# A change to a kernel

A Trainium2 kernel in Tile for eight cores. Each change is traced through the code before it is run; then its result is given, and at the end why.

## The inputs

From the reference program:

~~~python
kernel_name = 'mk_xattn_ffn_d2_seqx_r4_e722a4'
~~~

The reference program's inputs, by name, type and shape, before any split over the cores:

~~~text
x: bfloat16 [4, 512, 512]
ctx_1024: bfloat16 [4, 512, 256]
fside_BxSx2_0: bfloat16 [4, 512, 2]
L0_xattn_Wq: bfloat16 [128, 256]
L0_xattn_bq: bfloat16 [128]
L0_xattn_Wk: bfloat16 [128, 256]
L0_xattn_bk: bfloat16 [128]
L0_ffn_router_weight: bfloat16 [512]
L0_ffn_router_bias: bfloat16 [1]
L0_ffn_w1: bfloat16 [512, 2048]
L0_ffn_b1: bfloat16 [2048]
L0_ffn_w2: bfloat16 [2048, 512]
L0_ffn_b2: bfloat16 [512]
L1_xattn_Wq: bfloat16 [512, 512]
L1_xattn_Wkv: bfloat16 [256, 1024]
L1_xattn_Wout: bfloat16 [512, 512]
L1_xattn_bout: bfloat16 [512]
L1_ffn_weight: bfloat16 [512, 512]
L1_ffn_bias: bfloat16 [512]
~~~

## The kernel

This version passes the check below.

~~~python
import numpy as np
import concourse.bass as bass
from concourse import mybir
from concourse.libnrt import PhysicalAddress, get_dma_mask_from_physical, logical_to_physical_core_id
A = mybir.AluOpType
F = mybir.ActivationFunctionType
AX = mybir.AxisListType
BF = mybir.dt.bfloat16
F32 = mybir.dt.float32
EPS = 1e-5
MAGIC = 12582912.0
def input_shard_spec():
    return {
        "x": (("core_a", "core_b"), "hbm", None),
        "ctx_1024": (("core_a", "core_b"), None, None),
        "fside_BxSx2_0": (("core_a", "core_b"), None, None),
    }
def route_to_rank0(arm, rank):
    base = arm.logical - arm.logical % 8
    dst = logical_to_physical_core_id(base, arm.node_id_4, trn_type="TRN2")
    src = logical_to_physical_core_id(base + rank, arm.node_id_4, trn_type="TRN2")
    return PhysicalAddress.from_phys(dst, node_id=arm.node_id_4), get_dma_mask_from_physical(src, dst)
def kernel(tc, ins, outs):
    nc = tc.nc
    out = outs[0]
    x_in = ins["x"][0]
    ctx_in = ins["ctx_1024"][0]
    pos_in = ins["fside_BxSx2_0"][0]
    bf_np = mybir.dt.np(BF)
    ident_np = np.eye(128, dtype=np.float32).astype(bf_np)
    freqs = 10000.0 ** (-np.arange(4, dtype=np.float64) / 4.0) / (2.0 * np.pi)
    f8 = np.repeat(freqs, 2)
    sgn = np.tile(np.array([-1.0, 1.0]), 4)
    cst = np.zeros((128, 36), np.float32)
    cst[:, 0:16] = np.tile(f8 * sgn, 2)[None]
    cst[:, 16:32] = np.tile(f8, 2)[None]
    for i in range(4):
        cst[:, 32 + i] = (np.arange(128) // 16) % 4 == i
    ident_d = nc.inline_tensor(ident_np, name="ident_c")
    cst_d = nc.inline_tensor(cst, name="cst_c")
    pid = nc.vector.partition_id()
    ENG = mybir.EngineType
    with (
        tc.sbuf_pool(name="sb", bufs=1) as sb,
        tc.sbuf_pool(name="wk", bufs=2) as wk,
        tc.sbuf_pool(name="pt", bufs=3) as ptp,
        tc.psum_pool(name="lg", bufs=2) as lgp,
        tc.psum_pool(name="mm", bufs=3) as mmp,
        tc.psum_pool(name="avp", bufs=1) as avp,
    ):
        def mm_ps(dt=F32):
            return mmp.tile([128, 512] if dt == F32 else [128, 1024], dt, name="mm")
        def lg_ps():
            return lgp.tile([128, 1024], F32, name="lg")
        def vcopy(d, s):
            nc.vector.tensor_copy(d, s)
        def acopy(d, s):
            nc.scalar.copy(d, s)
        cstt = sb.tile([128, 36], F32, name="cstt")
        pos = sb.tile([128, 4, 2], BF, name="pos")
        ident = sb.tile([128, 128], BF, name="ident")
        ctx_sb = sb.tile([128, 4, 256], BF, name="ctx_sb")
        wqk = sb.tile([128, 2, 256], BF, name="wqk")
        bqk = sb.tile([128, 2], BF, name="bqk")
        x_sb = sb.tile([128, 2, 512], BF, name="x_sb")
        wkv = sb.tile([128, 2, 1024], BF, name="wkv")
        w1 = sb.tile([128, 4, 2048], BF, name="w1")
        b1r = sb.tile([16, 128], BF, name="b1r")
        bc = sb.tile([128, 4, 512], BF, name="bc")
        rb = sb.tile([128, 1], BF, name="rb")
        w2 = sb.tile([128, 16, 512], BF, name="w2")
        wq1 = sb.tile([128, 4, 512], BF, name="wq1")
        wl = sb.tile([128, 4, 512], BF, name="wl")
        wout = sb.tile([128, 4, 512], BF, name="wout")
        every = [sb.tile([128, 2, 8, 256], BF, name=f"every{t}") for t in range(2)]
        mine = [sb.tile([128, 512], BF, name=f"mine{t}") for t in range(2)]
        ov = out.rearrange("b (h t p) d -> p t (b h) d", h=2, t=2)
        with (tc.collective(replica_groups=[list(range(8))], shared_outs=[every[0][:], every[1][:]], sems=4) as cc,
              tc.manual_schedule(engines={ENG.PE, ENG.Activation, ENG.SP, ENG.DVE, ENG.Pool})):
            nc.sync.dma_start(out=ctx_sb[:], in_=ctx_in.rearrange("(k p) c -> p k c", p=128))
            nc.scalar.dma_start(out=ident[:], in_=ident_d[:, :])
            nc.scalar.dma_start(out=wqk[:, 1, :], in_=ins["L0_xattn_Wk"][:, :])
            nc.sync.dma_start(out=wqk[:, 0, :], in_=ins["L0_xattn_Wq"][:, :])
            nc.scalar.dma_start(out=pos[:], in_=pos_in.rearrange("(k p) c -> p k c", p=128))
            nc.scalar.dma_start(out=cstt[:], in_=cst_d[:, :])
            nc.scalar.preload_act_table(F.Exp)
            nc.gpsimd.dma_start(out=bqk[:, 1:2], in_=ins["L0_xattn_bk"][:].unsqueeze(1))
            nc.gpsimd.dma_start(out=bqk[:, 0:1], in_=ins["L0_xattn_bq"][:].unsqueeze(1))
            nc.sync.dma_start(out=wkv[:, :, 512:1024], in_=ins["L1_xattn_Wkv"].rearrange("(k p) c -> p k c", p=128)[:, :, 512:1024])
            nc.sync.dma_start(out=x_sb[:], in_=x_in.rearrange("(t p) d -> p t d", p=128))
            nc.sync.dma_start(out=wkv[:, :, 0:512], in_=ins["L1_xattn_Wkv"].rearrange("(k p) c -> p k c", p=128)[:, :, 0:512])
            nc.gpsimd.dma_start(out=b1r[:], in_=ins["L0_ffn_b1"].rearrange("(j p) -> j p", p=128))
            nc.gpsimd.dma_start(out=rb[:], in_=ins["L0_ffn_router_bias"][:].partition_broadcast(128))
            nc.gpsimd.dma_start(out=bc[:, 3, :], in_=ins["L0_ffn_router_weight"][:].partition_broadcast(128))
            for k in range(4):
                nc.sync.dma_start(out=w1[:, k, :], in_=ins["L0_ffn_w1"][k * 128:(k + 1) * 128, :])
            nc.sync.dma_start(out=bc[:, 0, :], in_=ins["L0_ffn_b2"][:].partition_broadcast(128))
            for k in range(4):
                nc.sync.dma_start(out=w2[:, 4 * k:4 * k + 4, :], in_=ins["L0_ffn_w2"][k * 512:(k + 1) * 512, :].rearrange("(k p) c -> p k c", p=128))
            nc.sync.dma_start(out=wq1[:], in_=ins["L1_xattn_Wq"].rearrange("(k p) c -> p k c", p=128))
            nc.sync.dma_start(out=bc[:, 1, :], in_=ins["L1_xattn_bout"][:].partition_broadcast(128))
            nc.sync.dma_start(out=wl[:], in_=ins["L1_ffn_weight"].rearrange("(k p) c -> p k c", p=128))
            nc.sync.dma_start(out=wout[:], in_=ins["L1_xattn_Wout"].rearrange("(k p) c -> p k c", p=128))
            nc.sync.dma_start(out=bc[:, 2, :], in_=ins["L1_ffn_bias"][:].partition_broadcast(128))
            neghalf = sb.tile([128, 1], F32, name="neghalf")
            nc.vector.memset(neghalf[:], -0.5)
            ones_f = sb.tile([128, 128], F32, name="ones_f")
            nc.vector.memset(ones_f[:], 1.0 / (512.0 * 512.0))
            vp = sb.tile([128, 4, 32, 18], BF, name="vp")
            nc.gpsimd.memset(vp[:, :, :, 16:18], 1.0)
            def transpose_to(ps, srcs, o=0):
                for i, s in enumerate(srcs):
                    nc.tensor.transpose(ps[:, o + i * 128:o + (i + 1) * 128], s, ident[:])
            def ln_st(pieces, tag):
                n = len(pieces)
                st = wk.tile([128, n, 6], F32, name="st_" + tag)
                for i, s in enumerate(pieces):
                    nc.vector.bn_stats(st[:, i, :], s)
                return st, tag
            def ln_ag(st, tag):
                mv = wk.tile([128, 2], F32, name="mv_" + tag)
                rs = wk.tile([128, 1], F32, name="rs_" + tag)
                nm = wk.tile([128, 1], F32, name="nm_" + tag)
                nc.vector.bn_aggr(mv[:], st[:])
                nc.vector.tensor_scalar_add(mv[:, 1:2], mv[:, 1:2], EPS)
                nc.gpsimd.tensor_tensor(rs[:], mv[:, 1:2], neghalf[:], op=A.pow)
                return mv, rs, nm
            def ln_s(pieces, tag):
                return ln_ag(*ln_st(pieces, tag))
            def ln_f(mv, rs, nm):
                nc.vector.tensor_scalar(nm[:], mv[:, 0:1], rs[:], -1.0, op0=A.mult, op1=A.mult)
                return rs, nm
            def ln_a(pieces, tag):
                return ln_f(*ln_s(pieces, tag))
            def ln_h(src, rs, nm, h, act=True):
                nc.vector.tensor_scalar(h[:, 0:256], src[:, 0:256], rs[:], nm[:], op0=A.mult, op1=A.add)
                if act:
                    nc.scalar.activation(h[:, 256:512], src[:, 256:512], F.Identity, bias=nm[:], scale=rs[:])
                else:
                    nc.vector.tensor_scalar(h[:, 256:512], src[:, 256:512], rs[:], nm[:], op0=A.mult, op1=A.add)
            def ln_t(h, hT, act=True):
                hTf = hT.rearrange("p a b -> p (a b)")
                if not act:
                    ps = mm_ps(BF)
                    transpose_to(ps, [h[:, i * 128:(i + 1) * 128] for i in range(4)])
                    vcopy(hTf, ps[:, 0:512])
                    return
                for o in range(2):
                    ps = mm_ps(BF)
                    transpose_to(ps, [h[:, (2 * o + i) * 128:(2 * o + i + 1) * 128] for i in range(2)])
                    (acopy if o else vcopy)(hTf[:, 256 * o:256 * o + 256], ps[:, 0:256])
            def ln_b(src, rs, nm, h, hT, act=True):
                ln_h(src, rs, nm, h, act)
                ln_t(h, hT, act)
            ctxT = sb.tile([128, 2, 512], BF, name="ctxT")
            wqkT = sb.tile([128, 4, 128], BF, name="wqkT")
            for j in range(2):
                ps = mm_ps(BF)
                transpose_to(ps, [ctx_sb[:, k, j * 128:(j + 1) * 128] for k in range(4)])
                (vcopy if j == 0 else acopy)(ctxT[:, j, :], ps[:, 0:512])
            wps = mm_ps(BF)
            transpose_to(wps, [wqk[:, 1, j * 128:(j + 1) * 128] for j in range(2)])
            vcopy(wqkT[:, 2:4, :].rearrange("p a b -> p (a b)"), wps[:, 0:256])
            posf = sb.tile([128, 4, 2], F32, name="posf")
            ang = sb.tile([128, 4, 2, 16], F32, name="ang")
            kk = sb.tile([128, 4, 2, 16], F32, name="kk")
            sc = sb.tile([128, 4, 2, 16], BF, name="sc")
            scq = sb.tile([128, 2, 2, 16], BF, name="scq")
            bqkf = sb.tile([128, 2], F32, name="bqkf")
            nc.vector.tensor_copy(bqkf[:], bqk[:])
            h0 = sb.tile([128, 2, 512], BF, name="h0")
            h0T = sb.tile([128, 2, 4, 128], BF, name="h0T")
            qkT = sb.tile([128, 2, 512], BF, name="qkT")
            for i in (1, 0):
                ps = mm_ps()
                for j in range(2):
                    nc.tensor.matmul(ps[:], lhsT=wqkT[:, 2 * i + j, :], rhs=ctxT[:, j, :], start=j == 0, stop=j == 1)
                if i == 1:
                    nc.vector.tensor_scalar(qkT[:, i, :], ps[:], bqkf[:, i:i + 1], None, op0=A.add)
                    wps = mm_ps(BF)
                    transpose_to(wps, [wqk[:, 0, j * 128:(j + 1) * 128] for j in range(2)])
                    acopy(wqkT[:, 0:2, :].rearrange("p a b -> p (a b)"), wps[:, 0:256])
                else:
                    nc.scalar.activation(qkT[:, i, :], ps[:], F.Identity, bias=bqkf[:, i:i + 1])
            kraw = sb.tile([128, 4, 512], BF, name="kraw")
            kro = sb.tile([128, 4, 512], BF, name="kro")
            ksw = sb.tile([128, 4, 512], BF, name="ksw")
            kr = sb.tile([128, 4, 512], BF, name="kr")
            def kv_mm(ps, k, v):
                for j in range(2):
                    nc.tensor.matmul(ps, lhsT=ctxT[:, j, k * 128:(k + 1) * 128], rhs=wkv[:, j, 512 * v:512 * v + 512], start=j == 0, stop=j == 1)
            def v_ev(ps, k, eng):
                (vcopy if eng else acopy)(vp[:, k, :, 0:16], ps.rearrange("p (h e) -> p h e", h=32))
            def k_ev(ps, k):
                nc.scalar.copy(kraw[:, k, :], ps)
            def rope(eng, dst, sw, src, cs):
                n = src.shape[1]
                eng[0].tensor_tensor(dst, src, cs[:, 0, :].unsqueeze(1).to_broadcast([128, n, 16]), op=A.mult)
                s4 = src.rearrange("p h (a b) -> p h a b", b=2)
                w4 = sw.rearrange("p h (a b) -> p h a b", b=2)
                c4 = cs[:, 1, :].rearrange("p (a b) -> p a b", b=2)
                for b in range(2):
                    eng[1].tensor_tensor(w4[:, :, :, b], s4[:, :, :, 1 - b], c4[:, :, b].unsqueeze(1).to_broadcast([128, n, 8]), op=A.mult)
            def k_rope(k):
                v = lambda a: a.rearrange("p (h e) -> p h e", h=32)
                rope((nc.vector, nc.gpsimd), v(kro[:, k, :]), v(ksw[:, k, :]), v(kraw[:, k, :]), sc[:, k])
                nc.vector.tensor_tensor(kro[:, k, :], kro[:, k, :], ksw[:, k, :], op=A.add)
            def k_T(k, eng):
                ps = mm_ps(BF)
                transpose_to(ps, [kro[:, k, c * 128:(c + 1) * 128] for c in range(4)])
                (vcopy if eng else acopy)(kr[:, :, k * 128:(k + 1) * 128], ps[:, 0:512].rearrange("p (c n) -> p c n", c=4))
            attT = sb.tile([128, 4, 512], BF, name="attT")
            en = [lg_ps() for _ in range(2)]
            eps_ = [en[m // 2][:, 512 * (m % 2):512 * (m % 2) + 512] for m in range(4)]
            v0 = mm_ps()
            kv_mm(v0[:], 0, 1)
            en.append(None)
            for m in range(4):
                nc.tensor.matmul(eps_[m], lhsT=qkT[:, 0, m * 128:(m + 1) * 128], rhs=qkT[:, 1, :], start=True, stop=True)
            ats = [sb.tile([128, 512], BF, name=f"at{m}") for m in range(4)]
            nms = [wk.tile([128, 1], F32, name=f"nm{m}") for m in range(4)]
            sms = [wk.tile([128, 1], F32, name=f"sm{m}") for m in range(4)]
            xps = [None, None]
            atp = [None] * 4
            def at_max(m):
                nc.vector.tensor_reduce(nms[m][:], eps_[m], axis=AX.X, op=A.max, negate=True)
            def at_exp(m):
                nc.scalar.activation(ats[m][:], eps_[m], F.Exp, bias=nms[m][:], accum_out=sms[m][:])
            def at_norm(m):
                nc.vector.reciprocal(sms[m][:], sms[m][:])
                nc.vector.tensor_scalar_mul(ats[m][:], ats[m][:], sms[m][:])
            def at_T(m):
                atp[m] = mm_ps(BF)
                transpose_to(atp[m], [ats[m][:, n * 128:(n + 1) * 128] for n in range(4)])
            def at_copy(m, eng):
                (vcopy if eng else acopy)(attT[:, :, m * 128:(m + 1) * 128], atp[m][:, 0:512].rearrange("p (a b) -> p a b", a=4))
            def h0_apply(t):
                nc.vector.tensor_scalar(h0[:, t, :], x_sb[:, t, :], l0[t][1][:], l0[t][2][:], op0=A.mult, op1=A.add)
            def h0_T(t):
                ps = mm_ps(BF)
                transpose_to(ps, [h0[:, t, i * 128:(i + 1) * 128] for i in range(4)])
                acopy(h0T[:, t].rearrange("p a b -> p (a b)"), ps[:, 0:512])
            def x1_id(t):
                xps[t] = avp.tile([128, 512], F32, name="av") if t == 0 else mm_ps()
                nc.tensor.matmul(xps[t][:], lhsT=ident[:], rhs=x_sb[:, t, :], start=True, stop=False, skip_group_check=True)
            def x1_mm(m, t):
                for n in range(4):
                    nc.tensor.matmul(xps[t][:, m * 128:(m + 1) * 128], lhsT=h0T[:, t, n, :], rhs=attT[:, n, m * 128:(m + 1) * 128],
                                     start=False, stop=n == 3, skip_group_check=True)
            b1c = sb.tile([128, 16], F32, name="b1c")
            l0 = [ln_s([x_sb[:, t, :]], "l0") for t in range(2)]
            nc.gpsimd.tensor_copy(posf[:], pos[:])
            for s in range(2):
                nc.gpsimd.tensor_tensor(
                    ang[:, :, s].rearrange("p c (a b) -> p c a b", a=2),
                    cstt[:, 16 - 16 * s:32 - 16 * s].rearrange("p (a b) -> p a b", a=2).unsqueeze(1).to_broadcast([128, 4, 2, 8]),
                    posf[:].unsqueeze(3).to_broadcast([128, 4, 2, 8]), op=A.mult)
            nc.gpsimd.tensor_scalar(ang[:, :, 0, :], ang[:, :, 0, :], 0.25, None, op0=A.add)
            nc.gpsimd.tensor_scalar(kk[:], ang[:], MAGIC, -MAGIC, op0=A.add, op1=A.add)
            nc.gpsimd.tensor_tensor(ang[:], ang[:], kk[:], op=A.subtract)
            at_max(0)
            ln_f(*l0[0])
            h0_apply(0)
            v_ev(v0[:], 0, 0)
            at_exp(0)
            at_max(1)
            h0_T(0)
            at_exp(1)
            bps = mm_ps(BF)
            nc.tensor.transpose(bps[:, 0:16], b1r[:], ident[0:16, 0:16])
            at_norm(0)
            at_max(2)
            at_norm(1)
            x1_id(0)
            at_T(0)
            at_exp(2)
            vps = lg_ps()
            for i in range(2):
                kv_mm(vps[:, 512 * i:512 * i + 512], 1 + i, 1)
            at_max(3)
            nc.vector.tensor_copy(b1c[:], bps[:, 0:16])
            at_copy(0, 0)
            at_T(1)
            at_copy(1, 1)
            ln_f(*l0[1])
            at_exp(3)
            v_ev(vps[:, 0:512], 1, 0)
            h0_apply(1)
            at_norm(2)
            x1_mm(0, 0)
            at_T(2)
            at_copy(2, 0)
            h0_T(1)
            x1_mm(1, 0)
            at_norm(3)
            at_T(3)
            at_copy(3, 1)
            v_ev(vps[:, 512:1024], 2, 0)
            x1_mm(2, 0)
            x1_id(1)
            x1_mm(0, 1)
            x1_mm(1, 1)
            x1_mm(3, 0)
            x1_mm(2, 1)
            x1_mm(3, 1)
            nc.scalar.activation(sc[:], ang[:], F.Sin, scale=2.0 * np.pi * 0.9999998)
            nc.scalar.preload_act_table(F.Gelu_apprx_tanh)
            h1 = sb.tile([128, 2, 512], BF, name="h1")
            h1T = sb.tile([128, 2, 4, 128], BF, name="h1T")
            s1 = sb.tile([128, 2, 512], F32, name="s1")
            sig = sb.tile([128, 2], F32, name="sig")
            st1 = [ln_st([xps[t][:, 0:256], xps[t][:, 256:512]], "l1") for t in range(1)]
            l1 = [ln_ag(*st1[0])]
            st1.append(ln_st([xps[1][:, 0:256], xps[1][:, 256:512]], "l1"))
            kps = lg_ps()
            for i in range(2):
                kv_mm(kps[:, 512 * i:512 * i + 512], i, 0)
            ln_f(*l1[0])
            ln_b(xps[0][:], l1[0][1], l1[0][2], h1[:, 0, :], h1T[:, 0])
            l1.append(ln_ag(*st1[1]))
            k_ev(kps[:, 0:512], 0)
            k_ev(kps[:, 512:1024], 1)
            nc.vector.tensor_copy(scq[:], sc[:, bass.ds((pid & 1) * 2, 2)])
            x2 = sb.tile([128, 2, 512], F32, name="x2")
            x2b = sb.tile([128, 2, 512], BF, name="x2b")
            h2 = sb.tile([128, 2, 512], BF, name="h2")
            h2T = sb.tile([128, 2, 4, 128], BF, name="h2T")
            gT = sb.tile([128, 2, 16, 128], BF, name="gT")
            def ffn1(t, q):
                ps = mm_ps() if q == 2 else lgp.tile([128, 512], F32, name="lg")
                for jj in range(4):
                    f = 4 * q + jj
                    for k in range(4):
                        nc.tensor.matmul(ps[:, jj * 128:jj * 128 + 128], lhsT=w1[:, k, f * 128:(f + 1) * 128], rhs=h1T[:, t, k, :],
                                         start=k == 0, stop=k == 3, skip_group_check=True)
                for jj in range(4):
                    f = 4 * q + jj
                    nc.scalar.activation(gT[:, t, f, :], ps[:, jj * 128:jj * 128 + 128], F.Gelu_apprx_tanh, bias=b1c[:, f:f + 1])
            hbs = [wk.tile([128, 1], F32, name=f"hb{t}") for t in range(2)]
            def router(t):
                sco = wk.tile([128, 1], F32, name="sco")
                junk = wk.tile([128, 512], BF, name="junk")
                nc.vector.scalar_tensor_tensor(junk[:], h1[:, t, :], 1.0, bc[:, 3, :], op0=A.mult, op1=A.mult, accum_out=sco[:])
                nc.vector.tensor_scalar(hbs[t][:], sco[:], rb[:], 0.5, op0=A.add, op1=A.mult)
                nc.scalar.activation(hbs[t][:], hbs[t][:], F.Tanh)
            def resid(t):
                nc.vector.tensor_tensor(s1[:, t, :], xps[t][:], h1[:, t, :], op=A.add)
                nc.vector.tensor_scalar(sig[:, t:t + 1], hbs[t][:], 0.5, 0.5, op0=A.mult, op1=A.add)
                nc.vector.scalar_tensor_tensor(s1[:, t, :], bc[:, 0, :], sig[:, t:t + 1], s1[:, t, :], op0=A.mult, op1=A.add)
            ps2 = {}
            def ffn2_mm(t, hh, f0, f1):
                if f0 == 0:
                    ps2[t, hh] = mm_ps()
                cs = slice(256 * hh, 256 * hh + 256)
                for f in range(f0, f1):
                    nc.tensor.matmul(ps2[t, hh][:, 0:256], lhsT=gT[:, t, f, :], rhs=w2[:, f, cs], start=f == 0, stop=f == 15)
            def ffn2_out(t, hh):
                cs = slice(256 * hh, 256 * hh + 256)
                nc.vector.scalar_tensor_tensor(x2[:, t, cs], ps2[t, hh][:, 0:256], sig[:, t:t + 1], s1[:, t, cs], op0=A.mult, op1=A.add)
            qm = sb.tile([128, 2, 4, 4, 128], BF, name="qm")
            qro = sb.tile([128, 2, 512], BF, name="qro")
            qsw = sb.tile([128, 2, 512], BF, name="qsw")
            absum = sb.tile([128, 4], F32, name="absum")
            abs1 = sb.tile([128, 1], F32, name="abs1")
            wsc = sb.tile([128, 3], F32, name="wsc")
            wg = sb.tile([128, 4, 512], BF, name="wg")
            wn = sb.tile([128, 4, 512], BF, name="wn")
            def tern_a(k):
                nc.vector.tensor_reduce(absum[:, k:k + 1], wl[:, k, :], axis=AX.X, op=A.add, apply_absolute_value=True)
            def tern_b():
                sc_ps = mm_ps()
                nc.vector.tensor_reduce(abs1[:], absum[:], axis=AX.X, op=A.add)
                nc.tensor.matmul(sc_ps[:, 0:1], lhsT=ones_f[:], rhs=abs1[:], start=True, stop=True)
                nc.vector.tensor_scalar(wsc[:, 0:1], sc_ps[:, 0:1], -1.0, None, op0=A.mult)
                nc.vector.tensor_scalar(wsc[:, 1:2], sc_ps[:, 0:1], 1e-10, 0.5, op0=A.add, op1=A.mult)
                nc.vector.tensor_scalar(wsc[:, 2:3], sc_ps[:, 0:1], 1e-10, -0.5, op0=A.add, op1=A.mult)
            def tern_c(k):
                nc.vector.tensor_scalar(wg[:, k, :], wl[:, k, :], wsc[:, 1:2], None, op0=A.is_gt)
                nc.vector.scalar_tensor_tensor(wn[:, k, :], wl[:, k, :], wsc[:, 2:3], wg[:, k, :], op0=A.is_lt, op1=A.subtract)
            attn = sb.tile([128, 2, 512], BF, name="attn")
            aT = sb.tile([128, 2, 4, 128], BF, name="aT")
            qps = {}
            qps = [None, None]
            def q_mm(t, c0, c1):
                if c0 == 0:
                    qps[t] = mm_ps()
                cs = slice(128 * c0, 128 * c1)
                for k in range(4):
                    nc.tensor.matmul(qps[t][:, cs], lhsT=h2T[:, t, k, :], rhs=wq1[:, k, cs], start=k == 0, stop=k == 3, skip_group_check=True)
            def q_rope(t, c0, c1):
                v = lambda a: a[:, 128 * c0:128 * c1].rearrange("p (h e) -> p h e", e=16)
                rope((nc.vector, nc.vector), v(qro[:, t, :]), v(qsw[:, t, :]), v(qps[t][:]), scq[:, t])
                cs = slice(128 * c0, 128 * c1)
                nc.vector.tensor_tensor(qro[:, t, cs], qro[:, t, cs], qsw[:, t, cs], op=A.add)
            def q_T(t, c, both=False):
                ps = mm_ps(BF)
                transpose_to(ps, [qro[:, t, c * 128:(c + 1) * 128]])
                for i in range(4):
                    m = cstt[:, 32 + i:33 + i]
                    if both and i % 2:
                        nc.scalar.mul(qm[:, t, c, i, :], ps[:, 0:128], m)
                    else:
                        nc.vector.tensor_scalar_mul(qm[:, t, c, i, :], ps[:, 0:128], m)
            router(0)
            ffn1(0, 0)
            ln_f(*l1[1])
            ln_h(xps[1][:], l1[1][1], l1[1][2], h1[:, 1, :])
            ffn1(0, 1)
            ln_t(h1[:, 1, :], h1T[:, 1])
            k_rope(0)
            router(1)
            resid(0)
            ffn1(0, 2)
            resid(1)
            ffn1(0, 3)
            k_rope(1)
            def k_new(k):
                ps = mm_ps()
                kv_mm(ps[:], k, 0)
                k_ev(ps[:], k)
            k_new(2)
            tern_a(0)
            ffn2_mm(0, 0, 0, 16)
            ffn2_out(0, 0)
            k_new(3)
            k_rope(2)
            ffn2_mm(0, 1, 0, 16)
            tern_a(1)
            ffn2_out(0, 1)
            l2 = ln_s([x2[:, 0, 0:256], x2[:, 0, 256:512]], "l2")
            ps = mm_ps()
            kv_mm(ps[:], 3, 1)
            v_ev(ps[:], 3, 0)
            k_T(0, 1)
            ffn1(1, 0)
            ln_f(*l2)
            ln_h(x2[:, 0, :], l2[1], l2[2], h2[:, 0, :])
            k_rope(3)
            k_T(1, 1)
            ffn1(1, 1)
            ln_t(h2[:, 0, :], h2T[:, 0])
            tern_a(2)
            tern_a(3)
            ffn1(1, 2)
            q_mm(0, 0, 1)
            k_T(2, 1)
            q_rope(0, 0, 1)
            ffn1(1, 3)
            q_T(0, 0)
            nc.scalar.preload_act_table(F.Exp)
            nc.gpsimd.tensor_tensor(x2b[:, 0, :], x2[:, 0, :], bc[:, 1, :], op=A.add)
            k_T(3, 1)
            q_mm(0, 1, 4)
            q_rope(0, 1, 4)
            units = [(t, c, kc) for t in range(2) for c in range(4) for kc in range(4)]
            lgs = {}
            avs = {}
            pTs = {}
            def logits(u):
                t, c, kc = units[u]
                lg = lg_ps()
                for g in range(2):
                    nc.tensor.matmul(lg[:, 512 * g:512 * g + 512], lhsT=kr[64 * g:64 * g + 64, c, kc * 128:(kc + 1) * 128],
                                     rhs=qm[64 * g:64 * g + 64, t, c, :, :].rearrange("p i n -> p (i n)"), start=True, stop=True)
                lgs[u] = lg
            def expo(u):
                pT = ptp.tile([128, 8, 128], BF, name="pT")
                nc.scalar.activation(pT[:].rearrange("p a b -> p (a b)"), lgs[u][:], F.Exp, scale=0.25)
                pTs[u] = pT
            def av_mm(u):
                t, c, kc = units[u]
                if kc == 0:
                    avs[t, c] = avp.tile([128, 8, 64], F32, name="av")
                av = avs[t, c]
                for hl in range(8):
                    nc.tensor.matmul(av[:, hl, 0:17], lhsT=pTs[u][:, hl, :], rhs=vp[:, kc, 8 * c + hl, 0:17],
                                     start=kc == 0 and hl == 0, stop=kc == 3, skip_group_check=True)
                if kc == 3:
                    rden = wk.tile([128, 8], F32, name="rden")
                    nc.vector.reciprocal(rden[:], av[:, :, 16])
                    nc.vector.tensor_tensor(attn[:, t, c * 128:(c + 1) * 128].rearrange("p (h e) -> p h e", h=8), av[:, :, 0:16],
                                            rden[:].unsqueeze(2).to_broadcast([128, 8, 16]), op=A.mult)
            def a_T(t, cs):
                ps = mm_ps(BF)
                transpose_to(ps, [attn[:, t, c * 128:(c + 1) * 128] for c in cs])
                vcopy(aT[:, t, cs[0]:cs[-1] + 1, :].rearrange("p a b -> p (a b)"), ps[:, 0:128 * len(cs)])
            wT = sb.tile([128, 4, 512], BF, name="wT")
            def tern_d(i):
                ps = mm_ps(BF)
                transpose_to(ps, [wn[:, o, i * 128:(i + 1) * 128] for o in range(4)])
                vcopy(wT[:, i, :], ps[:, 0:512])
            x3b = sb.tile([128, 2, 512], F32, name="x3b")
            h3 = sb.tile([128, 2, 512], BF, name="h3")
            h3T = sb.tile([128, 2, 4, 128], BF, name="h3T")
            ops = {}
            def out_mm(t, cs):
                if t not in ops:
                    ops[t] = mm_ps()
                    nc.tensor.matmul(ops[t][:], lhsT=ident[:], rhs=x2b[:, t, :], start=True, stop=False)
                for c in cs:
                    nc.tensor.matmul(ops[t][:], lhsT=aT[:, t, c, :], rhs=wout[:, c, :], start=False, stop=c == 3)
            l3 = {}
            def tail_ln(t):
                l3[t] = ln_s([ops[t][:]], "l3")
            def tail_h(t, act):
                ln_f(*l3[t])
                ln_h(ops[t][:], l3[t][1], l3[t][2], h3[:, t, :], act)
            def tail_T(t, act):
                ln_t(h3[:, t, :], h3T[:, t], act)
            def x3_bias(t):
                nc.vector.tensor_tensor(x3b[:, t, :], ops[t][:], bc[:, 2, :], op=A.add)
            fps = {}
            def fin_mm(t, hh):
                fps[t, hh] = mm_ps()
                cs = slice(256 * hh, 256 * hh + 256)
                for i in range(4):
                    nc.tensor.matmul(fps[t, hh][:, 0:256], lhsT=h3T[:, t, i, :], rhs=wT[:, i, cs], start=i == 0, stop=i == 3)
                nc.vector.scalar_tensor_tensor(mine[t][:, cs], fps[t, hh][:, 0:256], wsc[:, 0:1], x3b[:, t, cs], op0=A.mult, op1=A.add)
            def gather(t):
                for arm in tc.SwitchCoreId([mybir.EngineType.Pool, mybir.EngineType.SP]):
                    rank = arm.logical % 8
                    dst, mask = route_to_rank0(arm, rank)
                    for hh in range(2):
                        cs = slice(256 * hh, 256 * hh + 256)
                        sem = cc.sems[2 * t + hh]
                        if rank:
                            cc.remote_dma(every[t][:, hh, rank, :], mine[t][:, cs], remote_sem=sem,
                                          pid=dst.pnc, routing_id=dst.rid, dma_engine_mask=mask)
                        else:
                            if hh == 0:
                                cc.wait_entry_barrier(synchronizes=[every[t][:]])
                            total = sum(bin(route_to_rank0(arm, r)[1]).count("1") for r in range(1, 8))
                            nc.sync.dma_start(out=ov[:, t, 0, cs], in_=mine[t][:, cs])
                            cc.wait_inc(sem, total, acquire=[every[t][:, hh]])
                            nc.sync.dma_start(out=ov[:, t, 1:8, cs], in_=every[t][:, hh, 1:8, :])
            L = lambda f, *a: (lambda: f(*a))
            l2b = {}
            def ln2_a():
                l2b[1] = ln_s([x2[:, 1, 0:256], x2[:, 1, 256:512]], "l2")
            def ln2_c():
                ln_t(h2[:, 1, :], h2T[:, 1], False)
            def ln2_b():
                ln_f(*l2b[1])
                ln_h(x2[:, 1, :], l2b[1][1], l2b[1][2], h2[:, 1, :], False)
                nc.gpsimd.tensor_tensor(x2b[:, 1, :], x2[:, 1, :], bc[:, 1, :], op=A.add)
            def tern_h(i, a):
                if a == 0:
                    tps[i] = mm_ps(BF)
                transpose_to(tps[i], [wn[:, o, i * 128:(i + 1) * 128] for o in (2 * a, 2 * a + 1)], 256 * a)
                if a == 1:
                    vcopy(wT[:, i, :], tps[i][:, 0:512])
            tps = {}
            fill = {
                0: [L(q_T, 0, 1), L(ffn2_mm, 1, 0, 8, 12)],
                1: [L(ffn2_mm, 1, 0, 12, 16), L(ffn2_out, 1, 0)],
                2: [L(ffn2_mm, 1, 1, 0, 5)],
                3: [L(ffn2_mm, 1, 1, 5, 10), L(q_T, 0, 2)],
                4: [L(ffn2_mm, 1, 1, 10, 16), L(ffn2_out, 1, 1), L(ln2_a)],
                5: [L(tern_b)],
                6: [L(ln2_b)],
                7: [L(q_T, 0, 3)],
                8: [L(ln2_c)],
                9: [L(a_T, 0, [0])],
                10: [L(q_mm, 1, 0, 1), L(q_mm, 1, 1, 2), L(q_rope, 1, 0, 1)],
                11: [L(q_mm, 1, 2, 4), L(q_rope, 1, 1, 4)],
                12: [L(q_T, 1, 0)],
                13: [L(q_T, 1, 1)],
                14: [L(a_T, 0, [1, 2])],
                15: [L(tern_c, 0)],
                16: [L(q_T, 1, 2)],
                17: [L(a_T, 0, [3]), L(tern_c, 1)],
                18: [L(out_mm, 0, [0])],
                19: [L(out_mm, 0, [1, 2]), L(tern_c, 2)],
                20: [L(out_mm, 0, [3]), L(tail_ln, 0), L(tern_c, 3)],
                21: [L(tern_h, 0, 0), L(tern_h, 0, 1)],
                22: [L(tail_h, 0, False), L(q_T, 1, 3)],
                23: [L(tern_h, 1, 0), L(tern_h, 1, 1)],
                24: [L(tern_h, 2, 0), L(tern_h, 2, 1)],
                25: [L(tail_T, 0, False), L(x3_bias, 0)],
                26: [L(tern_h, 3, 0), L(tern_h, 3, 1)],
                27: [L(fin_mm, 0, 0)],
                28: [L(fin_mm, 0, 1), L(gather, 0)],
                29: [L(a_T, 1, [0, 1, 2])],
                30: [L(out_mm, 1, [0, 1])],
                31: [L(out_mm, 1, [2])],
            }
            n = len(units)
            logits(0)
            ffn2_mm(1, 0, 0, 4)
            logits(1)
            ffn2_mm(1, 0, 4, 8)
            for u in range(n):
                expo(u)
                if u + 2 < n:
                    logits(u + 2)
                av_mm(u)
                for f in fill.get(u, []):
                    f()
            a_T(1, [3])
            out_mm(1, [3])
            tail_ln(1)
            tail_h(1, True)
            tail_T(1, True)
            x3_bias(1)
            fin_mm(1, 0)
            fin_mm(1, 1)
            gather(1)
~~~

## The check

Each version is built for the chip and then run in the instruction-level simulator with its race detector on. The run must end, and the outputs must be finite and agree with the reference within bounds. A version can fail by a data race, a semaphore race, a deadlock, NaN or inf, wrong values, a read of memory that it has not written, or a refusal by the build. The simulator fills memory that was never written with NaN and refuses most reads of bytes that still belong to an earlier tile. Tile gives a tile its slot at its first write; tiles of one tag take their slots in the order in which the code first writes them, while other ready work may be reordered; a deadlock over slots is found when the kernel is built.

## Change 1, to the kernel above

~~~diff
--- before.py
+++ after.py
@@ -9,6 +9,7 @@
 F32 = mybir.dt.float32
 EPS = 1e-5
 MAGIC = 12582912.0
+GUARD = 0.97 * (60.0 * 4.0) ** 2
 def input_shard_spec():
     return {
         "x": (("core_a", "core_b"), "hbm", None),
@@ -201,6 +202,11 @@
                 c4 = cs[:, 1, :].rearrange("p (a b) -> p a b", b=2)
                 for b in range(2):
                     eng[1].tensor_tensor(w4[:, :, :, b], s4[:, :, :, 1 - b], c4[:, :, b].unsqueeze(1).to_broadcast([128, n, 8]), op=A.mult)
+            gmax = {}
+            def guard_k(k):
+                gmax[k] = guard_n2(n2k[:, k:k + 1], kraw[:, k, :])
+            def guard_q(t):
+                gmax[4 + t] = guard_n2(n2[:, 1:2], qro[:, t, :])
             def k_rope(k):
                 v = lambda a: a.rearrange("p (h e) -> p h e", h=32)
                 rope((nc.vector, nc.gpsimd), v(kro[:, k, :]), v(ksw[:, k, :]), v(kraw[:, k, :]), sc[:, k])
@@ -209,6 +215,19 @@
                 ps = mm_ps(BF)
                 transpose_to(ps, [kro[:, k, c * 128:(c + 1) * 128] for c in range(4)])
                 (vcopy if eng else acopy)(kr[:, :, k * 128:(k + 1) * 128], ps[:, 0:512].rearrange("p (c n) -> p c n", c=4))
+            n2k = sb.tile([128, 4], F32, name="n2k")
+            n2 = sb.tile([128, 2], F32, name="n2")
+            n2b = sb.tile([128, 2], BF, name="n2b")
+            g1 = sb.tile([1, 2], F32, name="g1")
+            safe = [sb.tile([1, 1], mybir.dt.int32, name=f"safe{t}") for t in range(2)]
+            def guard_n2(dst, src):
+                sq = wk.tile([128, 32, 16], F32, name="sq")
+                nc.gpsimd.tensor_tensor(sq[:].rearrange("p h e -> p (h e)"), src, src, op=A.mult)
+                n = 8
+                while n:
+                    nc.gpsimd.tensor_tensor(sq[:, :, 0:n], sq[:, :, 0:n], sq[:, :, n:2 * n], op=A.add)
+                    n //= 2
+                return lambda: nc.vector.tensor_reduce(dst, sq[:, :, 0], axis=AX.X, op=A.max)
             attT = sb.tile([128, 4, 512], BF, name="attT")
             en = [lg_ps() for _ in range(2)]
             eps_ = [en[m // 2][:, 512 * (m % 2):512 * (m % 2) + 512] for m in range(4)]
@@ -368,14 +387,16 @@
             def tern_a(k):
                 nc.vector.tensor_reduce(absum[:, k:k + 1], wl[:, k, :], axis=AX.X, op=A.add, apply_absolute_value=True)
             def tern_b():
+                nc.vector.tensor_reduce(abs1[:], absum[:], axis=AX.X, op=A.add)
+            def tern_s():
                 sc_ps = mm_ps()
-                nc.vector.tensor_reduce(abs1[:], absum[:], axis=AX.X, op=A.add)
                 nc.tensor.matmul(sc_ps[:, 0:1], lhsT=ones_f[:], rhs=abs1[:], start=True, stop=True)
                 nc.vector.tensor_scalar(wsc[:, 0:1], sc_ps[:, 0:1], -1.0, None, op0=A.mult)
                 nc.vector.tensor_scalar(wsc[:, 1:2], sc_ps[:, 0:1], 1e-10, 0.5, op0=A.add, op1=A.mult)
                 nc.vector.tensor_scalar(wsc[:, 2:3], sc_ps[:, 0:1], 1e-10, -0.5, op0=A.add, op1=A.mult)
+            def tern_g(k):
+                nc.gpsimd.tensor_scalar(wg[:, k, :], wl[:, k, :], wsc[:, 1:2], None, op0=A.is_gt)
             def tern_c(k):
-                nc.vector.tensor_scalar(wg[:, k, :], wl[:, k, :], wsc[:, 1:2], None, op0=A.is_gt)
                 nc.vector.scalar_tensor_tensor(wn[:, k, :], wl[:, k, :], wsc[:, 2:3], wg[:, k, :], op0=A.is_lt, op1=A.subtract)
             attn = sb.tile([128, 2, 512], BF, name="attn")
             aT = sb.tile([128, 2, 4, 128], BF, name="aT")
@@ -392,15 +413,17 @@
                 rope((nc.vector, nc.vector), v(qro[:, t, :]), v(qsw[:, t, :]), v(qps[t][:]), scq[:, t])
                 cs = slice(128 * c0, 128 * c1)
                 nc.vector.tensor_tensor(qro[:, t, cs], qro[:, t, cs], qsw[:, t, cs], op=A.add)
-            def q_T(t, c, both=False):
+            def q_T(t, c):
                 ps = mm_ps(BF)
                 transpose_to(ps, [qro[:, t, c * 128:(c + 1) * 128]])
-                for i in range(4):
-                    m = cstt[:, 32 + i:33 + i]
-                    if both and i % 2:
-                        nc.scalar.mul(qm[:, t, c, i, :], ps[:, 0:128], m)
-                    else:
-                        nc.vector.tensor_scalar_mul(qm[:, t, c, i, :], ps[:, 0:128], m)
+                if t == 0 and c == 0:
+                    for i in range(4):
+                        nc.vector.tensor_scalar_mul(qm[:, t, c, i, :], ps[:, 0:128], cstt[:, 32 + i:33 + i])
+                else:
+                    qT = wk.tile([128, 128], BF, name="qT")
+                    vcopy(qT[:], ps[:, 0:128])
+                    nc.gpsimd.tensor_tensor(qm[:, t, c], qT[:].unsqueeze(1).to_broadcast([128, 4, 128]),
+                                            cstt[:, 32:36].unsqueeze(2).to_broadcast([128, 4, 128]), op=A.mult)
             router(0)
             ffn1(0, 0)
             ln_f(*l1[1])
@@ -414,6 +437,7 @@
             resid(1)
             ffn1(0, 3)
             k_rope(1)
+            guard_k(0)
             def k_new(k):
                 ps = mm_ps()
                 kv_mm(ps[:], k, 0)
@@ -424,6 +448,7 @@
             ffn2_out(0, 0)
             k_new(3)
             k_rope(2)
+            guard_k(1)
             ffn2_mm(0, 1, 0, 16)
             tern_a(1)
             ffn2_out(0, 1)
@@ -436,6 +461,8 @@
             ln_f(*l2)
             ln_h(x2[:, 0, :], l2[1], l2[2], h2[:, 0, :])
             k_rope(3)
+            guard_k(2)
+            guard_k(3)
             k_T(1, 1)
             ffn1(1, 1)
             ln_t(h2[:, 0, :], h2T[:, 0])
@@ -489,16 +516,73 @@
                 ps = mm_ps(BF)
                 transpose_to(ps, [wn[:, o, i * 128:(i + 1) * 128] for o in range(4)])
                 vcopy(wT[:, i, :], ps[:, 0:512])
+            def guard_f(t):
+                if t == 0:
+                    nc.vector.tensor_reduce(n2[:, 0:1], n2k[:], axis=AX.X, op=A.max)
+                gmax[4 + t]()
+                vcopy(n2b[:], n2[:])
+            def guard_g(t):
+                ps = mm_ps(BF)
+                for i in range(2):
+                    nc.tensor.transpose(ps[0:1, i * 128:(i + 1) * 128], n2b[:, i:i + 1], ident[:])
+                nc.vector.tensor_reduce(g1[:], ps[0:1, 0:256].rearrange("p (a n) -> p a n", a=2), axis=AX.X, op=A.max)
+                nc.vector.tensor_tensor(g1[:, 0:1], g1[:, 0:1], g1[:, 1:2], op=A.mult)
+                nc.vector.tensor_scalar(safe[t][:], g1[:, 0:1], GUARD, None, op0=A.is_le)
+            oks = {}
+            def guard_l(t):
+                oks[t] = nc.values_load(safe[t][0:1, 0:1], min_val=0, max_val=1,
+                                        skip_runtime_bounds_check_because="it is the result of a comparison, 0 or 1")
+            def fallback(t):
+                lg, tp = mm_ps(), mm_ps(BF)
+                with tc.If(oks[t] < 1):
+                    with tc.For_i(0, 4) as c:
+                        kc = wk.tile([128, 1, 512], BF, name="fkc")
+                        qc = wk.tile([128, 1, 4, 128], BF, name="fqc")
+                        vc = wk.tile([128, 4, 1, 8, 18], BF, name="fvc")
+                        vcopy(kc[:], kr[:, bass.ds(c, 1), :])
+                        vcopy(qc[:], qm[:, t, bass.ds(c, 1), :, :])
+                        vcopy(vc[:, :, 0], vp[:, :, bass.ds(c * 8, 8), :])
+                        ac = wk.tile([128, 1, 2, 4, 16], BF, name="fac")
+                        with tc.For_i(0, 4) as i:
+                            qi = wk.tile([128, 1, 128], BF, name="fqi")
+                            vi = wk.tile([128, 4, 2, 1, 18], BF, name="fvi")
+                            ai = wk.tile([128, 2, 1, 16], BF, name="fai")
+                            vcopy(qi[:], qc[:, 0, bass.ds(i, 1), :])
+                            for g in range(2):
+                                vcopy(vi[:, :, g], vc[:, :, 0, bass.ds(i + 4 * g, 1), :])
+                                nc.tensor.matmul(lg[:], lhsT=qi[64 * g:64 * g + 64, 0, :], rhs=kc[64 * g:64 * g + 64, 0, :], start=True, stop=True)
+                                nm = wk.tile([128, 1], F32, name="fnm")
+                                p = wk.tile([128, 512], BF, name="fp")
+                                pT = wk.tile([128, 4, 128], BF, name="fpT")
+                                nc.vector.tensor_reduce(nm[:], lg[:], axis=AX.X, op=A.max)
+                                nc.vector.tensor_scalar(nm[:], nm[:], -0.25, None, op0=A.mult)
+                                nc.scalar.activation(p[:], lg[:], F.Exp, bias=nm[:], scale=0.25)
+                                transpose_to(tp, [p[:, k * 128:(k + 1) * 128] for k in range(4)])
+                                vcopy(pT[:].rearrange("p a b -> p (a b)"), tp[:, 0:512])
+                                for k in range(4):
+                                    nc.tensor.matmul(lg[:, 0:17], lhsT=pT[:, k, :], rhs=vi[:, k, g, 0, 0:17], start=k == 0, stop=k == 3)
+                                rd = wk.tile([128, 1], F32, name="frd")
+                                nc.vector.reciprocal(rd[:], lg[:, 16:17])
+                                nc.vector.tensor_scalar_mul(ai[:, g, 0, :], lg[:, 0:16], rd[:])
+                            vcopy(ac[:, 0, :, bass.ds(i, 1), :], ai[:])
+                        vcopy(attn[:, t, bass.ds(c * 128, 128)], ac[:].rearrange("p o g i e -> p (o g i e)"))
+                    transpose_to(tp, [attn[:, t, c * 128:(c + 1) * 128] for c in range(4)])
+                    vcopy(aT[:, t].rearrange("p a b -> p (a b)"), tp[:, 0:512])
+                    out_start(t)
             x3b = sb.tile([128, 2, 512], F32, name="x3b")
             h3 = sb.tile([128, 2, 512], BF, name="h3")
             h3T = sb.tile([128, 2, 4, 128], BF, name="h3T")
             ops = {}
+            def out_start(t):
+                nc.tensor.matmul(ops[t][:], lhsT=ident[:], rhs=x2b[:, t, :], start=True, stop=False, skip_group_check=True)
+                for c in range(3):
+                    nc.tensor.matmul(ops[t][:], lhsT=aT[:, t, c, :], rhs=wout[:, c, :], start=False, stop=False, skip_group_check=True)
             def out_mm(t, cs):
                 if t not in ops:
                     ops[t] = mm_ps()
-                    nc.tensor.matmul(ops[t][:], lhsT=ident[:], rhs=x2b[:, t, :], start=True, stop=False)
+                    nc.tensor.matmul(ops[t][:], lhsT=ident[:], rhs=x2b[:, t, :], start=True, stop=False, skip_group_check=True)
                 for c in cs:
-                    nc.tensor.matmul(ops[t][:], lhsT=aT[:, t, c, :], rhs=wout[:, c, :], start=False, stop=c == 3)
+                    nc.tensor.matmul(ops[t][:], lhsT=aT[:, t, c, :], rhs=wout[:, c, :], start=False, stop=c == 3, skip_group_check=True)
             l3 = {}
             def tail_ln(t):
                 l3[t] = ln_s([ops[t][:]], "l3")
@@ -533,6 +617,9 @@
                             nc.sync.dma_start(out=ov[:, t, 0, cs], in_=mine[t][:, cs])
                             cc.wait_inc(sem, total, acquire=[every[t][:, hh]])
                             nc.sync.dma_start(out=ov[:, t, 1:8, cs], in_=every[t][:, hh, 1:8, :])
+            def guard_kmax():
+                for k in range(4):
+                    gmax[k]()
             L = lambda f, *a: (lambda: f(*a))
             l2b = {}
             def ln2_a():
@@ -551,35 +638,35 @@
                     vcopy(wT[:, i, :], tps[i][:, 0:512])
             tps = {}
             fill = {
-                0: [L(q_T, 0, 1), L(ffn2_mm, 1, 0, 8, 12)],
-                1: [L(ffn2_mm, 1, 0, 12, 16), L(ffn2_out, 1, 0)],
-                2: [L(ffn2_mm, 1, 1, 0, 5)],
+                0: [L(q_T, 0, 1), L(ffn2_mm, 1, 0, 8, 12), L(tern_b)],
+                1: [L(ffn2_mm, 1, 0, 12, 16), L(ffn2_out, 1, 0), L(guard_q, 0)],
+                2: [L(ffn2_mm, 1, 1, 0, 5), L(tern_s)],
                 3: [L(ffn2_mm, 1, 1, 5, 10), L(q_T, 0, 2)],
                 4: [L(ffn2_mm, 1, 1, 10, 16), L(ffn2_out, 1, 1), L(ln2_a)],
-                5: [L(tern_b)],
-                6: [L(ln2_b)],
-                7: [L(q_T, 0, 3)],
+                5: [L(q_T, 0, 3)],
+                6: [L(ln2_b), L(tern_g, 0)],
+                7: [L(guard_kmax)],
                 8: [L(ln2_c)],
-                9: [L(a_T, 0, [0])],
+                9: [L(a_T, 0, [0]), L(guard_f, 0)],
                 10: [L(q_mm, 1, 0, 1), L(q_mm, 1, 1, 2), L(q_rope, 1, 0, 1)],
-                11: [L(q_mm, 1, 2, 4), L(q_rope, 1, 1, 4)],
-                12: [L(q_T, 1, 0)],
-                13: [L(q_T, 1, 1)],
-                14: [L(a_T, 0, [1, 2])],
-                15: [L(tern_c, 0)],
-                16: [L(q_T, 1, 2)],
-                17: [L(a_T, 0, [3]), L(tern_c, 1)],
-                18: [L(out_mm, 0, [0])],
-                19: [L(out_mm, 0, [1, 2]), L(tern_c, 2)],
-                20: [L(out_mm, 0, [3]), L(tail_ln, 0), L(tern_c, 3)],
+                11: [L(q_mm, 1, 2, 4), L(guard_g, 0)],
+                12: [L(q_rope, 1, 1, 4)],
+                13: [L(q_T, 1, 0), L(tern_g, 1), L(tern_c, 0)],
+                14: [L(a_T, 0, [1, 2]), L(q_T, 1, 1), L(guard_q, 1)],
+                15: [L(q_T, 1, 2)],
+                16: [L(q_T, 1, 3), L(tern_c, 1)],
+                17: [L(a_T, 0, [3]), L(tern_g, 2)],
+                18: [L(out_mm, 0, [0]), L(guard_l, 0)],
+                19: [L(out_mm, 0, [1, 2]), L(tern_g, 3), L(tern_c, 2)],
+                20: [L(fallback, 0), L(out_mm, 0, [3]), L(tail_ln, 0)],
                 21: [L(tern_h, 0, 0), L(tern_h, 0, 1)],
-                22: [L(tail_h, 0, False), L(q_T, 1, 3)],
-                23: [L(tern_h, 1, 0), L(tern_h, 1, 1)],
-                24: [L(tern_h, 2, 0), L(tern_h, 2, 1)],
+                22: [L(tail_h, 0, False), L(guard_f, 1)],
+                23: [L(tern_h, 1, 0), L(tern_h, 1, 1), L(tern_c, 3)],
+                24: [L(tern_h, 2, 0), L(tern_h, 2, 1), L(guard_g, 1)],
                 25: [L(tail_T, 0, False), L(x3_bias, 0)],
                 26: [L(tern_h, 3, 0), L(tern_h, 3, 1)],
                 27: [L(fin_mm, 0, 0)],
-                28: [L(fin_mm, 0, 1), L(gather, 0)],
+                28: [L(fin_mm, 0, 1), L(gather, 0), L(guard_l, 1)],
                 29: [L(a_T, 1, [0, 1, 2])],
                 30: [L(out_mm, 1, [0, 1])],
                 31: [L(out_mm, 1, [2])],
@@ -597,6 +684,7 @@
                 for f in fill.get(u, []):
                     f()
             a_T(1, [3])
+            fallback(1)
             out_mm(1, [3])
             tail_ln(1)
             tail_h(1, True)
~~~

### Trace

1. The diff, hunk by hunk.
 - `GUARD` constant is added.
 - `gmax`, `guard_k`, `guard_q` call `guard_n2` on `kraw` or `qro`.
 - `n2k`, `n2`, `n2b`, `g1`, `safe` are new `sb` tiles. `guard_n2` allocates `sq` [128,32,16] F32 from `wk`, squares and folds it on GpSimd, and returns a lambda that reduces it on VectorE.
 - `tern_b` is split: reduction in `tern_b`, matmul and `wsc` in `tern_s`. `wg` moves to GpSimd in `tern_g`.
 - `q_T` copies PSUM to `qT` (`wk`), then GpSimd writes `qm`, except at (0,0).
 - `guard_k(0..3)` are called among the `k_rope` calls.
 - `guard_f`, `guard_g`, `guard_l`, `fallback` are added, with `wk` tags `fkc` to `frd` and two `mm` tiles per fallback.
 - `out_start` is added; `out_mm` gets `skip_group_check=True`.
 - `guard_kmax` is added, the fill table is reordered, and `fallback(1)` stands before `out_mm(1, [3])`.

2. Space: the growth is large. The `sb` tiles before the change, padded to 32 bytes, come to 181664 bytes per partition, and the new small ones add 192, giving 181856. `pt` is 3 × 2048 = 6144, giving 188000. The old `wk` tags come to 1984 bytes, twice 3968, giving 191968. The new `wk` tags are 2048 (`sq`) + 256 + 1024 + 1024 + 1152 + 256 + 256 + 288 + 64 + 32 + 1024 + 1024 + 32 = 8480, twice 16960, giving 208928. The Trainium skill's SBUF page leaves about 208 KiB usable, 212992 bytes. About 4 KiB remain, so it fits.

3. Does `guard_n2` meet operand rules? `sq`, `kraw` and `qro` are all SBUF, so GpSimd may read them. `kraw[:, k, :]` is written by `k_ev(k)` before each guard: `guard_k(0)` and `guard_k(1)` follow the `kps` evacuations, and `guard_k(2)`, `guard_k(3)` follow `k_new(2)`, `k_new(3)`. The fold runs n = 8, 4, 2, 1 and reads `sq[:, :, n:2n]`, which the square wrote. Column 0 holds the sum of 16 squares. The values and initialisation are sound.

4. Who reads `sq`, and when? The only VectorE reader is `return lambda: nc.vector.tensor_reduce(dst, sq[:, :, 0], ...)`. It is not issued in `guard_k`; the lambda is stored in `gmax[k]`. For k = 0..3 it is issued by `guard_kmax`, which stands in fill entry 7. For `gmax[4]` it is issued by `guard_f(0)`, fill entry 9.

5. Does the `sq` tag have enough slots? The pool is `tc.sbuf_pool(name="wk", bufs=2)`, and all `sq` tiles share one tag.
 - `guard_k(0)`: first write takes slot 0.
 - `guard_k(1)`: first write takes slot 1.
 - `guard_k(2)`: needs slot 0 released. Tile 0 still has an accessor to come, the reduction `gmax[0]()` in fill 7.
 - `guard_k(3)`: needs slot 1, held for `gmax[1]()` in fill 7.
 - `guard_q(0)` in fill 1 would be the fifth tile.
 Four results are thus held at once, with a fifth before the first reduction, against two slots.

6. Can the reduction run early and free slot 0? `tc.manual_schedule` lists `ENG.DVE` and `ENG.Pool`, so each engine keeps the written order. On Pool, the square of `guard_k(2)` stands before everything from there on: `x2b`, the `qm` product of `q_T(0, 1)` in fill 0, and the `l2` `pow` of `ln2_a` in fill 4. On VectorE, `gmax[0]()` stands behind `ln2_b` in fill 6, whose `ln_f(*l2b[1])` reads `rs` written by that Pool `pow`.
 The circle is: Pool's `guard_k(2)` waits for slot 0; slot 0 waits for VectorE's `gmax[0]()`; VectorE waits before it at `ln_f` for `rs`; `rs` waits behind `guard_k(2)` on Pool.

7. Does the circle depend on queue order only for that one link? A second link gives the same. `qm[:, 0, 1]` is made on Pool after `guard_k(2)`, and `logits` for unit 4, issued at u = 2, reads it on TensorE. The VectorE copies of later transposes, such as `q_T(0, 2)` in fill 3, wait on TensorE work behind that matmul and precede fill 7. So VectorE cannot reach `guard_kmax` either way. Were Pool reordered instead, tiles of one tag still take slots in code order, and `guard_q(0)`'s tile stays behind too; but the listed engines are manual, so this does not rescue it.

8. Could slot 0 be freed at the last GpSimd add, before the lambda is called? A release depends on all accessors of a tile, and the reduction accesses that tile. If it were released early, the reduction would read bytes owned by tile 2, which is also a failure, but accessors written later in the code do count, so waiting is what the rule gives.

9. Remaining places, briefly. `tern_s` in fill 2 precedes `tern_g(0)` in fill 6, so `wsc` exists. Each `tern_g(k)` precedes its `tern_c(k)`: 0 in 6 then 13, 1 in 13 then 16, 2 in 17 then 19, 3 in 19 then 23. `tern_h(0,0)` in fill 21, however, transposes `wn` blocks o in (0, 1), and `tern_h(0,1)` reads `wn[:, 3]`, which is first written by `tern_c(3)` in fill 23.

10. That last point is a second fault: at fill 21 `wn[:, 3, 0:128]` has never been written, since `tern_c(3)` moved from fill 20 to fill 23 while `tern_h(0, 1)` stayed at 21. The read would be of unwritten memory, NaN in the simulator. It lies later than the slot circle.

11. The `mm` slots in `fallback(0)`: `ops[0]`, `lg` and `tp` make three, equal to `bufs=3`, and both are done before `tern_h` in fill 21 needs a slot. `fallback(1)` has `ops[1]`, `lg`, `tp` likewise; the `fin_mm(0, …)` tiles are consumed by then. How `values_load` and `tc.If` behave under the manual schedule is not printed, and nothing rests on it.

12. Ranking. The `sq` circle is certain on every schedule of the fixed Pool and VectorE orders and is found while the kernel is built, before any instruction could read the unwritten part of `wn`. The forecast is a deadlock over the two `sq` slots, first met at `guard_k(2)`, with the `wn[:, 3]` read behind it.

Verdict before the run: it deadlocks (chance of passing: 2 in 100).

### Result

The version deadlocked.

~~~text
concourse.bass_interp.DeadlockException: Deadlock detected!
Tile sq_660 (needed by I-661, InstTensorTensor from kernel.py::225) is waiting for a slot of tag 'sq' (without tag= or offset=, a tile's tag is its name) of pool 'wk' (bufs=2); all of that tag's slots are held by sq_551, sq_588.
If the tiles on a line above must be live at the same time, raise bufs= for their tag or give some of them another tag.
Core 0, ins I-662, InstTensorTensor from kernel.py::228 deadlocked waiting for instruction I-661, InstTensorTensor from kernel.py::225 to complete in instruction I-662
Core 0, ins I-663, InstTensorTensor from kernel.py::228 deadlocked waiting for instruction I-661, InstTensorTensor from kernel.py::225 to complete in instruction I-663
Core 0, ins I-663, InstTensorTensor from kernel.py::228 deadlocked waiting for instruction I-662, InstTensorTensor from kernel.py::228 to complete in instruction I-663
Core 0, ins I-664, InstTensorTensor from kernel.py::228 deadlocked waiting for instruction I-663, InstTensorTensor from kernel.py::228 to complete in instruction I-664
Core 0, ins I-665, InstTensorTensor from kernels/tile_own_b80
~~~

## Trying a fix

Steps 5 and 6 found it: `sq_660`, square of `guard_k(2)`, waits while `sq_551` and `sq_588`, from `guard_k(0)` and `guard_k(1)`, hold both slots of tag `sq` (`bufs=2`) for reductions in fill 7. Step 10's early `wn[:, 3]` read is mended too. The message's last line is cut.

~~~diff
--- before.py
+++ after.py
@@ -205,7 +205,7 @@
             gmax = {}
             def guard_k(k):
-                gmax[k] = guard_n2(n2k[:, k:k + 1], kraw[:, k, :])
+                gmax[k] = guard_n2(n2k[:, k:k + 1], kraw[:, k, :], hs[k])
             def guard_q(t):
-                gmax[4 + t] = guard_n2(n2[:, 1:2], qro[:, t, :])
+                gmax[4 + t] = guard_n2(n2[:, 1:2], qro[:, t, :], hs[4 + t])
             def k_rope(k):
                 v = lambda a: a.rearrange("p (h e) -> p h e", h=32)
@@ -221,12 +221,14 @@
             g1 = sb.tile([1, 2], F32, name="g1")
             safe = [sb.tile([1, 1], mybir.dt.int32, name=f"safe{t}") for t in range(2)]
-            def guard_n2(dst, src):
+            hs = [sb.tile([128, 32], F32, name=f"hs{i}") for i in range(6)]
+            def guard_n2(dst, src, hsum):
                 sq = wk.tile([128, 32, 16], F32, name="sq")
                 nc.gpsimd.tensor_tensor(sq[:].rearrange("p h e -> p (h e)"), src, src, op=A.mult)
                 n = 8
                 while n:
-                    nc.gpsimd.tensor_tensor(sq[:, :, 0:n], sq[:, :, 0:n], sq[:, :, n:2 * n], op=A.add)
+                    o = hsum[:].unsqueeze(2) if n == 1 else sq[:, :, 0:n]
+                    nc.gpsimd.tensor_tensor(o, sq[:, :, 0:n], sq[:, :, n:2 * n], op=A.add)
                     n //= 2
-                return lambda: nc.vector.tensor_reduce(dst, sq[:, :, 0], axis=AX.X, op=A.max)
+                return lambda: nc.vector.tensor_reduce(dst, hsum[:], axis=AX.X, op=A.max)
             attT = sb.tile([128, 4, 512], BF, name="attT")
             en = [lg_ps() for _ in range(2)]
@@ -659,8 +661,8 @@
                 18: [L(out_mm, 0, [0]), L(guard_l, 0)],
                 19: [L(out_mm, 0, [1, 2]), L(tern_g, 3), L(tern_c, 2)],
-                20: [L(fallback, 0), L(out_mm, 0, [3]), L(tail_ln, 0)],
+                20: [L(fallback, 0), L(out_mm, 0, [3]), L(tail_ln, 0), L(tern_c, 3)],
                 21: [L(tern_h, 0, 0), L(tern_h, 0, 1)],
                 22: [L(tail_h, 0, False), L(guard_f, 1)],
-                23: [L(tern_h, 1, 0), L(tern_h, 1, 1), L(tern_c, 3)],
+                23: [L(tern_h, 1, 0), L(tern_h, 1, 1)],
                 24: [L(tern_h, 2, 0), L(tern_h, 2, 1), L(guard_g, 1)],
                 25: [L(tail_T, 0, False), L(x3_bias, 0)],
~~~

Every accessor of `sq` is now on Pool, so two slots serve all six calls, and the late reductions read six lasting tiles of 128 bytes. The total of step 2 grows by 768 to 209696 bytes of about 208 KiB. `tern_c(3)` now follows `tern_g(3)` and precedes `tern_h(0, 1)`. The main remaining risk is the part the deadlock hid: `values_load`, `tc.If` and the nested loops of `fallback` beside the collective. A pass is likelier than not. Chance of passing: 72 in 100.

The patched version passed the check.

The run confirms that the patched version passes the whole check; it was not run on a chip. The patch cures the fault for the check and keeps the late reductions, at a cost of 768 bytes per partition. Issuing each reduction right after its fold would be another place to mend, but would give up that deferral. The `tern_c(3)` move was not tested alone, and the run does not show whether the body of `fallback` was executed.

## Why change 1 failed

The rule, from the message: tiles of one tag that must be live at the same time may not exceed its `bufs`. A stored lambda counts as an access where it is called, not where it is made. The kernel before the change had no `sq` tile.

The second fault, read from the code, has its own rule: a block must be written before its first read. Before the change, `tern_c(3)` in fill 20 stood ahead of `tern_h(0, 1)` in fill 21 and protected it.

On a chip. The build stops while the instructions are being ordered, so no program exists and nothing reaches a chip.

The trace in hindsight. Step 5 decided it by counting the `sq` tiles against two slots, and step 6 closed the circle through the Pool `pow`. Step 7's second link stops the engines earlier: `logits` of unit 4 holds TensorE at u = 2, so VectorE already stops at the `wsc` operations of `tern_s` in fill 2. The space sum in step 2 recounts to 208928. The fault of step 10 was never reached, because the build stopped first; the patched version lacks it. The result bears out step 8: a slot stays held for an access written later in the code. Step 11 left `values_load` and `tc.If` open; the patched version builds and passes with both.

To carry over. When a change defers the last read of a tile through a stored lambda, count the tiles of that tag that must be live together up to the deferred read against `bufs`; a tile whose last access comes earlier gives its slot back. Then check whether the reading engine, in its written order, needs anything the blocked engine has yet to issue.
